# Start-up order of constants, weights and slot clearing, group-wise loading in the expert FFN, and the pacing of FFN work against the attention chunks

A Trainium2 kernel in Tile, reviewed for correctness before it was run.

## The reference

~~~python
import numpy as np
import jax
import jax.numpy as jnp
def _softmax(x, axis=-1):
    return jax.nn.softmax(x, axis=axis)
def _gelu(x):
    return jax.nn.gelu(x, approximate=True)
def _silu(x):
    return jax.nn.silu(x)
def _sigmoid(x):
    return jax.nn.sigmoid(x)
def _layernorm(x, axis=-1, eps=1e-05):
    m = jnp.mean(x, axis=axis, keepdims=True)
    v = jnp.var(x, axis=axis, keepdims=True)
    return (x - m) / jnp.sqrt(v + eps)
def _scatter_add(tgt, idx, src, axis=0):
    return tgt.at[idx].add(src)
def _segment_sum(src, seg, n):
    return jax.ops.segment_sum(src, seg, n)
kernel_name = 'mk_macaron_d1_jaxref_r4_be4fd2'
def setup_inputs(seed: int=0):
    np.random.seed(seed)
    _w = jnp.asarray
    def _L0_attn_setup():
        import jax, jax.numpy as jnp
        import numpy as np
        from jax.scipy.linalg import solve_triangular
        HID = 256
        H = 4
        D = HID // H
        P = H * D
        KW = 4
        C = 64
        EPS = 1e-05
        def _dwconv_silu(x, w):
            y = jax.lax.conv_general_dilated(x.transpose(0, 2, 1), w, window_strides=(1,), padding=[(KW - 1, 0)], feature_group_count=P, dimension_numbers=('NCH', 'OIH', 'NCH'))
            return jax.nn.silu(y).transpose(0, 2, 1)
        def _forward(x, Wq, Wk, Wv, Wb, conv_q_w, conv_k_w, conv_v_w, rms_w, Wo):
            B, L, _ = x.shape
            nc = L // C
            dt = x.dtype
            q = _dwconv_silu(x @ Wq, conv_q_w).reshape(B, L, H, D)
            k = _dwconv_silu(x @ Wk, conv_k_w).reshape(B, L, H, D)
            v = _dwconv_silu(x @ Wv, conv_v_w).reshape(B, L, H, D)
            q = q / jnp.linalg.norm(q, axis=-1, keepdims=True)
            k = k / jnp.linalg.norm(k, axis=-1, keepdims=True)
            beta = jax.nn.sigmoid(x @ Wb)
            def to_chunks(t):
                return t.transpose(0, 2, 1, 3).reshape(B, H, nc, C, D).transpose(2, 0, 1, 3, 4)
            Qc = to_chunks(q) * D ** (-0.5)
            Kc = to_chunks(k)
            Vc = to_chunks(v)
            Bc = beta.transpose(0, 2, 1).reshape(B, H, nc, C, 1).transpose(2, 0, 1, 3, 4)
            I32 = jnp.eye(C, dtype=jnp.float32)
            M = jnp.tril(jnp.ones((C, C), dt))
            def step(S, ch):
                Q, K, V, bt = ch
                Kb = K * bt
                Vb = V * bt
                A = jnp.eye(C, dtype=dt) + jnp.tril(jnp.einsum('bhcd,bhed->bhce', Kb, K), -1)
                T = solve_triangular(A.astype(jnp.float32), jnp.broadcast_to(I32, A.shape), lower=True).astype(dt)
                W = T @ Kb
                U = T @ Vb
                St = S.swapaxes(-1, -2)
                mid = U - W @ St
                O = Q @ St + jnp.einsum('bhcd,bhed->bhce', Q, K) * M @ mid
                S_new = S + mid.swapaxes(-1, -2) @ K
                return (S_new, O)
            S0 = jnp.zeros((B, H, D, D), dt)
            S, Os = jax.lax.scan(step, S0, (Qc, Kc, Vc, Bc))
            o = Os.transpose(1, 0, 3, 2, 4).reshape(B, L, H, D)
            o = o * jax.lax.rsqrt(jnp.mean(o * o, axis=-1, keepdims=True) + EPS) * rms_w
            o = o.reshape(B, L, P) @ Wo
            return (o, S)
        def _reference_tuple_inner(x, Wq, Wk, Wv, Wb, conv_q_w, conv_k_w, conv_v_w, rms_w, Wo):
            return _forward(x, Wq, Wk, Wv, Wb, conv_q_w, conv_k_w, conv_v_w, rms_w, Wo)
        key = jax.random.key(seed)
        ks = jax.random.split(key, 10)
        B, L = (4, 1024)
        f32 = jnp.float32
        return {'x': jax.random.normal(ks[0], (B, L, HID), f32), 'Wq': jax.random.normal(ks[1], (HID, P), f32) * 0.02, 'Wk': jax.random.normal(ks[2], (HID, P), f32) * 0.02, 'Wv': jax.random.normal(ks[3], (HID, P), f32) * 0.02, 'Wb': jax.random.normal(ks[4], (HID, H), f32) * 0.02, 'conv_q_w': jax.random.normal(ks[5], (P, 1, KW), f32) * 0.2, 'conv_k_w': jax.random.normal(ks[6], (P, 1, KW), f32) * 0.2, 'conv_v_w': jax.random.normal(ks[7], (P, 1, KW), f32) * 0.2, 'rms_w': jnp.ones((D,), f32), 'Wo': jax.random.normal(ks[8], (P, HID), f32) * 0.02}
    _L0_attn_in = _L0_attn_setup()
    def _L0_ffn_setup():
        import jax, jax.numpy as jnp
        import numpy as np
        TOP_K = 2
        key = jax.random.key(seed)
        k_x, k_g, k_w1, k_w2, k_w3 = jax.random.split(key, 5)
        B, S, D, H, E = (2, 128, 256, 128, 8)
        x = jax.random.normal(k_x, (B, S, D), dtype=jnp.float32)
        gate_w = jax.random.normal(k_g, (D, E), dtype=jnp.float32) * D ** (-0.5)
        w1 = jax.random.normal(k_w1, (E, D, H), dtype=jnp.float32) * 0.02
        w2 = jax.random.normal(k_w2, (E, H, D), dtype=jnp.float32) * 0.02
        w3 = jax.random.normal(k_w3, (E, D, H), dtype=jnp.float32) * 0.02
        return {'x': x, 'gate_w': gate_w, 'w1': w1, 'w2': w2, 'w3': w3}
    _L0_ffn_in = _L0_ffn_setup()
    _d = {'L0_attn_x': _L0_attn_in['x'], 'L0_attn_Wq': _L0_attn_in['Wq'], 'L0_attn_Wk': _L0_attn_in['Wk'], 'L0_attn_Wv': _L0_attn_in['Wv'], 'L0_attn_Wb': _L0_attn_in['Wb'], 'L0_attn_conv_q_w': _L0_attn_in['conv_q_w'], 'L0_attn_conv_k_w': _L0_attn_in['conv_k_w'], 'L0_attn_conv_v_w': _L0_attn_in['conv_v_w'], 'L0_attn_rms_w': _L0_attn_in['rms_w'], 'L0_attn_Wo': _L0_attn_in['Wo'], 'L0_ffn_gate_w': _L0_ffn_in['gate_w'], 'L0_ffn_w1': _L0_ffn_in['w1'], 'L0_ffn_w2': _L0_ffn_in['w2'], 'L0_ffn_w3': _L0_ffn_in['w3']}
    _x0 = _d['L0_attn_x']
    _d['L0_attn_x'] = jax.random.normal(jax.random.fold_in(jax.random.key(seed), 1), (2, 4096, 256), dtype=_x0.dtype)
    del _x0
    return _d
def reference(L0_attn_x, L0_attn_Wq, L0_attn_Wk, L0_attn_Wv, L0_attn_Wb, L0_attn_conv_q_w, L0_attn_conv_k_w, L0_attn_conv_v_w, L0_attn_rms_w, L0_attn_Wo, L0_ffn_gate_w, L0_ffn_w1, L0_ffn_w2, L0_ffn_w3):
    def _L0_attn_ref(x, Wq, Wk, Wv, Wb, conv_q_w, conv_k_w, conv_v_w, rms_w, Wo):
        import jax, jax.numpy as jnp
        import numpy as np
        from jax.scipy.linalg import solve_triangular
        HID = 256
        H = 4
        D = HID // H
        P = H * D
        KW = 4
        C = 64
        EPS = 1e-05
        def _dwconv_silu(x, w):
            y = jax.lax.conv_general_dilated(x.transpose(0, 2, 1), w, window_strides=(1,), padding=[(KW - 1, 0)], feature_group_count=P, dimension_numbers=('NCH', 'OIH', 'NCH'))
            return jax.nn.silu(y).transpose(0, 2, 1)
        def _forward(x, Wq, Wk, Wv, Wb, conv_q_w, conv_k_w, conv_v_w, rms_w, Wo):
            B, L, _ = x.shape
            nc = L // C
            dt = x.dtype
            q = _dwconv_silu(x @ Wq, conv_q_w).reshape(B, L, H, D)
            k = _dwconv_silu(x @ Wk, conv_k_w).reshape(B, L, H, D)
            v = _dwconv_silu(x @ Wv, conv_v_w).reshape(B, L, H, D)
            q = q / jnp.linalg.norm(q, axis=-1, keepdims=True)
            k = k / jnp.linalg.norm(k, axis=-1, keepdims=True)
            beta = jax.nn.sigmoid(x @ Wb)
            def to_chunks(t):
                return t.transpose(0, 2, 1, 3).reshape(B, H, nc, C, D).transpose(2, 0, 1, 3, 4)
            Qc = to_chunks(q) * D ** (-0.5)
            Kc = to_chunks(k)
            Vc = to_chunks(v)
            Bc = beta.transpose(0, 2, 1).reshape(B, H, nc, C, 1).transpose(2, 0, 1, 3, 4)
            I32 = jnp.eye(C, dtype=jnp.float32)
            M = jnp.tril(jnp.ones((C, C), dt))
            def step(S, ch):
                Q, K, V, bt = ch
                Kb = K * bt
                Vb = V * bt
                A = jnp.eye(C, dtype=dt) + jnp.tril(jnp.einsum('bhcd,bhed->bhce', Kb, K), -1)
                T = solve_triangular(A.astype(jnp.float32), jnp.broadcast_to(I32, A.shape), lower=True).astype(dt)
                W = T @ Kb
                U = T @ Vb
                St = S.swapaxes(-1, -2)
                mid = U - W @ St
                O = Q @ St + jnp.einsum('bhcd,bhed->bhce', Q, K) * M @ mid
                S_new = S + mid.swapaxes(-1, -2) @ K
                return (S_new, O)
            S0 = jnp.zeros((B, H, D, D), dt)
            S, Os = jax.lax.scan(step, S0, (Qc, Kc, Vc, Bc))
            o = Os.transpose(1, 0, 3, 2, 4).reshape(B, L, H, D)
            o = o * jax.lax.rsqrt(jnp.mean(o * o, axis=-1, keepdims=True) + EPS) * rms_w
            o = o.reshape(B, L, P) @ Wo
            return (o, S)
        def _reference_tuple_inner(x, Wq, Wk, Wv, Wb, conv_q_w, conv_k_w, conv_v_w, rms_w, Wo):
            return _forward(x, Wq, Wk, Wv, Wb, conv_q_w, conv_k_w, conv_v_w, rms_w, Wo)
        return _reference_tuple_inner(x, Wq, Wk, Wv, Wb, conv_q_w, conv_k_w, conv_v_w, rms_w, Wo)[0]
    def _L0_ffn_ref(x, gate_w, w1, w2, w3):
        import jax, jax.numpy as jnp
        import numpy as np
        TOP_K = 2
        B, S, D = x.shape
        E = gate_w.shape[1]
        xf = x.reshape(B * S, D)
        T = B * S
        logits = xf @ gate_w
        scores = jax.nn.softmax(logits, axis=-1)
        top_scores, top_idx = jax.lax.top_k(scores, TOP_K)
        scale = jnp.zeros((T, E), dtype=x.dtype).at[jnp.arange(T)[:, None], top_idx].set(top_scores)
        xs = scale.T[:, :, None] * xf[None, :, :]
        h = jax.nn.silu(jnp.einsum('etd,edh->eth', xs, w1)) * jnp.einsum('etd,edh->eth', xs, w3)
        y = jnp.einsum('eth,ehd->etd', h, w2)
        out = y.sum(axis=0)
        return out.reshape(B, S, D)
    x = L0_attn_x
    x = x + 0.5 * _L0_ffn_ref(_layernorm(x, axis=-1), L0_ffn_gate_w, L0_ffn_w1, L0_ffn_w2, L0_ffn_w3)
    x = x + _L0_attn_ref(_layernorm(x, axis=-1), L0_attn_Wq, L0_attn_Wk, L0_attn_Wv, L0_attn_Wb, L0_attn_conv_q_w, L0_attn_conv_k_w, L0_attn_conv_v_w, L0_attn_rms_w, L0_attn_Wo)
    x = x + 0.5 * _L0_ffn_ref(_layernorm(x, axis=-1), L0_ffn_gate_w, L0_ffn_w1, L0_ffn_w2, L0_ffn_w3)
    return x
_drawn_inputs = setup_inputs
def setup_inputs(seed=0):
    import zlib
    import numpy as np
    out = dict(_drawn_inputs(seed))
    spreads = {'L0_attn_rms_w': (1.0, 0.2)}
    factors = {'L0_ffn_gate_w': 8.0, 'L0_ffn_w1': 8.0, 'L0_ffn_w2': 8.0, 'L0_ffn_w3': 8.0}
    for name, (base, spread) in spreads.items():
        noise = np.random.default_rng([zlib.crc32(name.encode()), seed]).standard_normal(out[name].shape)
        drawn = base * np.exp(spread * noise) if base else spread * noise
        out[name] = jnp.asarray(drawn.astype(out[name].dtype))
    for name, factor in factors.items():
        out[name] = (out[name] * factor).astype(out[name].dtype)
    return out
~~~

## The kernel before

This version passed the check below.

~~~python
from contextlib import ExitStack
import concourse.bass as bass
import concourse.tile as tile
from concourse import mybir
from concourse.bass import ts
from concourse.masks import make_identity, make_upper_triangular
from concourse._compat import with_exitstack
F32 = mybir.dt.float32
I32 = mybir.dt.int32
U32 = mybir.dt.uint32
AF = mybir.ActivationFunctionType
ALU = mybir.AluOpType
AX = mybir.AxisListType
@with_exitstack
def kernel_body(
    ctx: ExitStack,
    tc: tile.TileContext,
    x: bass.AP,
    Wq: bass.AP,
    Wk: bass.AP,
    Wv: bass.AP,
    Wb: bass.AP,
    conv_q_w: bass.AP,
    conv_k_w: bass.AP,
    conv_v_w: bass.AP,
    rms_w: bass.AP,
    Wo: bass.AP,
    gate_w: bass.AP,
    w1: bass.AP,
    w2: bass.AP,
    w3: bass.AP,
    out: bass.AP,
):
    nc = tc.nc
    P = 128
    B, L, DM = x.shape
    KC = DM // P
    E, _, FH = w1.shape
    H = Wb.shape[1]
    D = DM // H
    NP = H // 2
    KW = conv_q_w.shape[2]
    NT = 4
    TB = NT * P
    EPS = 1e-5
    GB = 4
    GT = GB * NT
    NTL = (2 * GT * P + E * (P - 1)) // P
    NTL += NTL % 2
    P2 = 2 * P
    NH = B * H
    BP = B * NP
    NU = L // P2
    NS = NU // 2
    NG = NU // GB
    XB = 32
    NC = P // XB
    const = ctx.enter_context(tc.tile_pool(name="const", bufs=1))
    blk = ctx.enter_context(tc.tile_pool(name="blk", bufs=2))
    wk = ctx.enter_context(tc.tile_pool(name="wk", bufs=2))
    sm = ctx.enter_context(tc.tile_pool(name="sm", bufs=3))
    ps = ctx.enter_context(tc.tile_pool(name="ps", bufs=2, space=bass.MemoryType.PSUM))
    dram = ctx.enter_context(tc.tile_pool(name="dram", bufs=1, space=bass.MemoryType.DRAM))
    xv = x.rearrange("b (u t p) d -> u b p t d", p=P, t=2)
    ov = out.rearrange("b (u t p) d -> u b p t d", p=P, t=2)
    gate_sb = const.tile([P, KC, E], F32, name="gate_sb")
    nc.scalar.dma_start(gate_sb, gate_w.rearrange("(kc p) e -> p kc e", p=P))
    WROW = 2 * KC * FH + DM
    wcat = dram.tile([E * P, WROW], F32, name="wcat")
    wv = wcat.rearrange("(e p) c -> p e c", p=P)
    for i, w in enumerate((w1, w3)):
        for kc in range(KC):
            nc.scalar.dma_start(
                wv[:, :, ts(i * KC + kc, FH)], w[:, ts(kc, P), :].rearrange("e p f -> p e f")
            )
    nc.scalar.dma_start(wv[:, :, 2 * KC * FH :], w2.rearrange("e f d -> f e d"))
    wp_sb = const.tile([P, 3, KC, DM], F32, name="wp_sb")
    cw_sb = const.tile([P, 3 * KC, KW], F32, name="cw_sb")
    for i, (w, cw) in enumerate(((Wk, conv_k_w), (Wq, conv_q_w), (Wv, conv_v_w))):
        nc.scalar.dma_start(wp_sb[:, i], w.rearrange("(kc p) m -> p kc m", p=P))
        nc.scalar.dma_start(
            cw_sb[:, i * KC : (i + 1) * KC, :], cw.rearrange("(kc p) o j -> p kc (o j)", p=P)
        )
    wb_sb = const.tile([P, KC, H], F32, name="wb_sb")
    nc.scalar.dma_start(wb_sb, Wb.rearrange("(kc p) h -> p kc h", p=P))
    wo_sb = const.tile([P, KC, DM], F32, name="wo_sb")
    nc.scalar.dma_start(wo_sb, Wo.rearrange("(kc p) m -> p kc m", p=P))
    rw_sb = const.tile([P, 1], F32, name="rw_sb")
    for i in range(P // D):
        nc.scalar.dma_start(rw_sb[ts(i, D), :], rms_w.rearrange("(d o) -> d o", o=1))
    nc.vector.tensor_scalar_mul(wo_sb, wo_sb, rw_sb)
    ident = const.tile([P, P], F32, name="ident")
    make_identity(nc, ident)
    causal = const.tile([P, P], F32, name="causal")
    make_upper_triangular(nc, causal, val=1.0, diag=True)
    ones2 = const.tile([P, 2], F32, name="ones2")
    nc.gpsimd.memset(ones2, 0.0)
    for i in range(2):
        nc.gpsimd.memset(ones2[ts(i, D), i : i + 1], 1.0)
    iota_e = const.tile([P, E], F32, name="iota_e")
    iota_t = const.tile([P, NTL], F32, name="iota_t")
    iota_k = const.tile([P, GT], F32, name="iota_k")
    for tl, step in ((iota_e, 1), (iota_t, 1), (iota_k, P)):
        nc.gpsimd.iota(
            tl,
            pattern=[[step, tl.shape[1]]],
            base=0,
            channel_multiplier=0,
            allow_small_or_imprecise_dtypes=True,
        )
    before = const.tile([P, P], F32, name="before")
    make_upper_triangular(nc, before, val=1.0, diag=False)
    ones = const.tile([P, P], F32, name="ones")
    nc.gpsimd.memset(ones, 1.0)
    euler = const.tile([P, 1], F32, name="euler")
    nc.gpsimd.memset(euler, 2.718281828459045)
    reuler = const.tile([P, 1], F32, name="reuler")
    nc.gpsimd.memset(reuler, 0.36787944117144233)
    mhalf = const.tile([P, 1], F32, name="mhalf")
    nc.gpsimd.memset(mhalf, -0.5)
    half = const.tile([P, 1], F32, name="half")
    nc.gpsimd.memset(half, 0.5)
    S = const.tile([P, BP, P], F32, name="S")
    nc.gpsimd.memset(S, 0.0)
    carry = const.tile([P, 3 * KC, B, KW - 1], F32, name="carry")
    nc.gpsimd.memset(carry, 0.0)
    XT = [const.tile([P, NH, P], F32, name=f"XT_{i}") for i in range(2)]
    X = [const.tile([P, NH, 2 * XB], F32, name=f"X_{i}") for i in range(2)]
    for tl in XT + X:
        nc.gpsimd.memset(tl, 0.0)
    slots = [dram.tile([NTL * P, DM], F32, name=f"slots_{i}") for i in range(2)]
    made = [dram.tile([NTL * P, DM], F32, name=f"made_{i}") for i in range(2)]
    zero = const.tile([P, DM], F32, name="zero")
    nc.vector.memset(zero, 0.0)
    for s in slots:
        for i in range(NTL // 4):
            nc.sync.dma_start(
                s[ts(i, 4 * P), :].rearrange("(p r) d -> p r d", p=P),
                zero.unsqueeze(1).to_broadcast([P, 4, DM]),
            )
    Ld, gd, Xd, XTd = (
        [dram.tile([P, w], F32, name=f"{n}_{i}") for i in range(2)]
        for n, w in (("Ld", XB * XB), ("gd", XB), ("Xd", XB * XB), ("XTd", XB * XB))
    )
    mid1, mid2 = {}, {}
    def mm(o, lhsT, rhs, start=True, stop=True):
        nc.tensor.matmul(o, lhsT=lhsT, rhs=rhs, start=start, stop=stop)
    def rows(d):
        return d.rearrange("(a p) d -> p a d", p=P)
    def load(src, u, name):
        xt = blk.tile([P, NT, DM], F32, tag="x", name=f"x_{name}", bufs=6)
        if src is None:
            for b in range(B):
                nc.sync.dma_start(xt[:, ts(b, 2), :], xv[u, b])
        else:
            nc.sync.dma_start(xt, rows(src[u]))
        return xt
    def layernorm_T(xt, u):
        st = sm.tile([P, NT, 6], F32, tag="st", name=f"st_{u}")
        mv = sm.tile([P, NT, 2], F32, tag="mv", name=f"mv_{u}")
        for t in range(NT):
            nc.vector.bn_stats(st[:, t, :], xt[:, t, :])
        for t in range(NT):
            nc.vector.bn_aggr(mv[:, t, :], st[:, t, :])
        ve = sm.tile([P, NT], F32, tag="ve", name=f"ve_{u}")
        nc.vector.tensor_scalar_add(ve, mv[:, :, 1], EPS)
        rs = sm.tile([P, NT], F32, tag="rs", name=f"rs_{u}")
        nc.gpsimd.tensor_tensor(rs, ve, mhalf.to_broadcast([P, NT]), ALU.pow)
        xn = blk.tile([P, NT, DM], F32, tag="xn", name=f"xn_{u}", bufs=3)
        for t in range(NT):
            nc.vector.tensor_scalar(
                xn[:, t, :], xt[:, t, :], mv[:, t, 0:1], rs[:, t : t + 1], ALU.subtract, ALU.mult
            )
        xT = blk.tile([P, KC, TB], F32, tag="xn", name=f"xT_{u}", bufs=3)
        for kc in range(KC):
            pt = ps.tile([P, TB], F32, tag="tr", name=f"ptx_{u}_{kc}")
            for t in range(NT):
                nc.tensor.transpose(pt[:, ts(t, P)], xn[:, t, ts(kc, P)], ident)
            if kc % 2 == 0:
                nc.scalar.copy(xT[:, kc, :], pt)
            else:
                nc.vector.tensor_copy(xT[:, kc, :], pt)
        return mv, rs, xT
    def route(xt, i, pk, mk, u):
        mv, rs, xT = layernorm_T(xt, u)
        plg = ps.tile([P, NT, E], F32, tag="y", name=f"plg_{u}")
        for t in range(NT):
            for kc in range(KC):
                mm(plg[:, t, :], xT[:, kc, ts(t, P)], gate_sb[:, kc, :], kc == 0, kc == KC - 1)
        mx = sm.tile([P, NT], F32, tag="mx", name=f"mx_{u}")
        nc.vector.tensor_reduce(mx, plg, AX.X, ALU.max)
        lx = sm.tile([P, NT, E], F32, tag="lx", name=f"lx_{u}")
        nc.vector.tensor_tensor(
            lx, plg, mx.unsqueeze(2).to_broadcast([P, NT, E]), ALU.subtract
        )
        ex = sm.tile([P, NT, E], F32, tag="ex", name=f"ex_{u}")
        nc.gpsimd.tensor_tensor(
            ex.rearrange("p t e -> p (t e)"),
            euler.to_broadcast([P, NT * E]),
            lx.rearrange("p t e -> p (t e)"),
            ALU.pow,
        )
        se = sm.tile([P, NT], F32, tag="se", name=f"se_{u}")
        nc.vector.tensor_reduce(se, ex, AX.X, ALU.add)
        rse = sm.tile([P, NT], F32, tag="rse", name=f"rse_{u}")
        nc.vector.reciprocal(rse, se)
        m8 = sm.tile([P, NT, 8], F32, tag="m8", name=f"m8_{u}")
        i8 = sm.tile([P, NT, 8], U32, tag="i8", name=f"i8_{u}")
        for t in range(NT):
            nc.vector.max(m8[:, t, :], ex[:, t, :])
            nc.vector.max_index(i8[:, t, :], m8[:, t, :], ex[:, t, :])
        i2 = sm.tile([P, NT, 2], F32, tag="i2", name=f"i2_{u}")
        nc.vector.tensor_copy(i2, i8[:, :, 0:2])
        nc.vector.tensor_tensor(
            pk[:, ts(i, NT)],
            iota_e.unsqueeze(1).unsqueeze(1).to_broadcast([P, NT, 2, E]),
            i2.unsqueeze(3).to_broadcast([P, NT, 2, E]),
            ALU.is_equal,
        )
        nc.vector.tensor_tensor(
            mk[:, ts(i, NT), :], pk[:, ts(i, NT), 0, :], pk[:, ts(i, NT), 1, :], ALU.add
        )
        sc = sm.tile([P, NT, 2], F32, tag="sc", name=f"sc_{u}", bufs=GB + 1)
        nc.vector.tensor_tensor(
            sc, m8[:, :, 0:2], rse.unsqueeze(2).to_broadcast([P, NT, 2]), ALU.mult
        )
        nc.vector.tensor_tensor(sc, sc, rs.unsqueeze(2).to_broadcast([P, NT, 2]), ALU.mult)
        bi = sm.tile([P, NT, 2], F32, tag="bi", name=f"bi_{u}", bufs=GB + 1)
        nc.vector.scalar_tensor_tensor(
            bi, sc, -1.0, mv[:, :, 0:1].to_broadcast([P, NT, 2]), ALU.mult, ALU.mult
        )
        return sc, bi
    def place(pk, mk, u):
        run = sm.tile([P, GT + 1, E], F32, tag="run", name=f"run_{u}", bufs=2)
        nc.vector.memset(run[:, 0, :], 0.0)
        for t in range(GT):
            nc.vector.tensor_tensor(run[:, t + 1, :], run[:, t, :], mk[:, t, :], ALU.add)
        pr = ps.tile([P, GT + 1, E], F32, tag="y", name=f"pr_{u}")
        prf = pr.rearrange("p t e -> p (t e)")
        mm(prf, before, mk.rearrange("p t e -> p (t e)"), True, False)
        mm(prf, ones, run.rearrange("p t e -> p (t e)"), False, True)
        over = sm.tile([P, E, GT], F32, tag="over", name=f"over_{u}", bufs=1)
        nc.vector.tensor_tensor(
            over,
            pr[:, GT, :].unsqueeze(2).to_broadcast([P, E, GT]),
            iota_k.unsqueeze(1).to_broadcast([P, E, GT]),
            ALU.is_gt,
        )
        nt = sm.tile([P, E], F32, tag="nt", name=f"nt_{u}")
        nc.vector.tensor_reduce(nt, over, AX.X, ALU.add)
        end = sm.tile([P, E], F32, tag="end", name=f"end_{u}")
        nc.vector.tensor_tensor_scan(end, ones[:, 0:E], nt, 0.0, ALU.mult, ALU.add)
        ended = sm.tile([P, NTL, E], F32, tag="ended", name=f"ended_{u}", bufs=1)
        nc.vector.tensor_tensor(
            ended,
            end.unsqueeze(1).to_broadcast([P, NTL, E]),
            iota_t.unsqueeze(2).to_broadcast([P, NTL, E]),
            ALU.is_le,
        )
        te = sm.tile([P, NTL], F32, tag="te", name=f"te_{u}", bufs=2)
        nc.vector.tensor_reduce(te, ended, AX.X, ALU.add)
        tei = sm.tile([P, NTL], I32, tag="tei", name=f"tei_{u}", bufs=2)
        nc.vector.tensor_scalar_min(tei, te, float(E - 1))
        base = sm.tile([P, E], F32, tag="base", name=f"base_{u}")
        nc.vector.tensor_tensor(base, end, nt, ALU.subtract)
        nc.vector.tensor_scalar_mul(base, base, float(P))
        at = sm.tile([P, GT, E], F32, tag="atr", name=f"atr_{u}", bufs=2)
        nc.vector.tensor_tensor(
            at, pr[:, 0:GT, :], base.unsqueeze(1).to_broadcast([P, GT, E]), ALU.add
        )
        for k in range(2):
            nc.vector.tensor_tensor(pk[:, :, k, :], pk[:, :, k, :], at, ALU.mult)
        sl = sm.tile([P, GT, 2], F32, tag="sl", name=f"sl_{u}", bufs=2)
        nc.vector.tensor_reduce(sl, pk, AX.X, ALU.add)
        sli = sm.tile([P, GT, 2], I32, tag="sli", name=f"sli_{u}", bufs=3)
        nc.vector.tensor_copy(sli, sl)
        return sli, tei
    def ffn(g, src, dst, par, name):
        pk = sm.tile([P, GT, 2, E], F32, tag="pk", name=f"pk_{name}", bufs=1)
        mk = sm.tile([P, GT + 1, E], F32, tag="mk", name=f"mk_{name}", bufs=1)
        nc.vector.memset(mk[:, GT, :], 0.0)
        xs, terms = [], []
        for i in range(GB):
            xs.append(load(src, g * GB + i, f"{name}_{i}"))
            terms.append(route(xs[i], i, pk, mk, f"{name}_{i}"))
            yield 3.0
        sli, tei = place(pk, mk, name)
        put = []
        for t in range(GT):
            for k in range(2):
                sc, bi = terms[t // NT]
                row = wk.tile([P, DM], F32, tag="row", name=f"row_{name}_{t}_{k}", bufs=3)
                nc.scalar.activation(
                    row,
                    xs[t // NT][:, t % NT, :],
                    AF.Identity,
                    scale=sc[:, t % NT, k : k + 1],
                    bias=bi[:, t % NT, k : k + 1],
                )
                ins = nc.gpsimd.indirect_dma_start(
                    out=slots[par],
                    out_offset=bass.IndirectOffsetOnAxis(ap=sli[:, t, k : k + 1], axis=0),
                    in_=row,
                    in_offset=None,
                )
                for other in put:
                    tc.declare_no_dep(ins.ins, other, reason="slots are disjoint")
                put.append(ins.ins)
            if t % NT == NT - 1:
                yield 0.5
        for j in range(NTL // 2):
            v = f"{name}_{j}"
            we = []
            for i in range(2):
                r = nc.sync.value_load(
                    tei[0:1, 2 * j + i : 2 * j + i + 1], min_val=0, max_val=E - 1
                )
                w_i = wk.tile([P, WROW], F32, tag="we", name=f"we_{v}_{i}", bufs=3)
                nc.sync.dma_start(w_i, wcat[bass.ds(r * P, P), :])
                we.append(w_i)
            xi = wk.tile([P, 2, DM], F32, tag="xi", name=f"xi_{v}", bufs=2)
            nc.sync.dma_start(
                xi, slots[par][ts(j, 2 * P), :].rearrange("(i p) d -> p i d", p=P)
            )
            pt = ps.tile([P, 2, KC, P], F32, tag="tr", name=f"pxi_{v}")
            for i in range(2):
                for kc in range(KC):
                    nc.tensor.transpose(pt[:, i, kc, :], xi[:, i, ts(kc, P)], ident)
            xT = wk.tile([P, 2, KC, P], F32, tag="xiT", name=f"xiT_{v}")
            if j % 2 == 0:
                nc.scalar.copy(xT, pt)
            else:
                nc.vector.tensor_copy(xT, pt)
            p13 = ps.tile([FH, 2, 2, P], F32, tag="fa", name=f"p13_{v}")
            for w in range(2):
                for i in range(2):
                    for kc in range(KC):
                        mm(
                            p13[:, w, i, :],
                            we[i][:, ts(w * KC + kc, FH)],
                            xT[:, i, kc, :],
                            kc == 0,
                            kc == KC - 1,
                        )
            hs = wk.tile([FH, 2, P], F32, tag="hs", name=f"hs_{v}")
            nc.scalar.activation(hs, p13[:, 0], AF.Silu)
            nc.vector.tensor_tensor(hs, p13[:, 1], hs, ALU.mult)
            py = ps.tile([P, 2, DM], F32, tag="fa", name=f"py_{v}")
            for i in range(2):
                mm(py[:, i, :], hs[:, i, :], we[i][:, 2 * KC * FH :])
            yo = wk.tile([P, 2, DM], F32, tag="yo", name=f"yo_{v}")
            if j % 2 == 0:
                nc.vector.tensor_copy(yo, py)
            else:
                nc.scalar.copy(yo, py)
            nc.sync.dma_start(
                made[par][ts(j, 2 * P), :].rearrange("(i p) d -> p i d", p=P), yo
            )
            yield 3.2
        for i in range(GB):
            u = g * GB + i
            xt = load(src, u, f"{name}_{i}r")
            for a in range(NT):
                for k in range(2):
                    got = wk.tile([P, DM], F32, tag="row", name=f"got_{name}_{i}_{a}_{k}", bufs=3)
                    nc.gpsimd.indirect_dma_start(
                        out=got,
                        out_offset=None,
                        in_=made[par],
                        in_offset=bass.IndirectOffsetOnAxis(
                            ap=sli[:, i * NT + a, k : k + 1], axis=0
                        ),
                    )
                    nc.vector.scalar_tensor_tensor(
                        xt[:, a, :], got, 0.5, xt[:, a, :], ALU.mult, ALU.add
                    )
            if dst is None:
                for b in range(B):
                    nc.sync.dma_start(ov[u, b], xt[:, ts(b, 2), :])
            else:
                dst[u] = dram.tile([NT * P, DM], F32, name=f"mid1_{u}")
                nc.sync.dma_start(rows(dst[u]), xt)
            yield 0.5
    FFN_COST = GB * 4.0 + NTL // 2 * 3.2
    ks, qs, vs, nks, nqs = {}, {}, {}, {}, {}
    Ls = {}
    def project(u):
        v = f"a{u}"
        par = u // 2 % 2
        _, _, xT = layernorm_T(load(mid1, u, v), v)
        yield 1.0
        pb = ps.tile([P, 2, B, H], F32, tag="y", name=f"pb_{v}")
        for t in range(2):
            for b in range(B):
                for kc in range(KC):
                    mm(
                        pb[:, t, b, :],
                        xT[:, kc, ts(2 * b + t, P)],
                        wb_sb[:, kc, :],
                        kc == 0,
                        kc == KC - 1,
                    )
        bl = sm.tile([P, 2 * NH], F32, tag="bl", name=f"bl_{v}")
        nc.vector.tensor_copy(bl, pb.rearrange("p t b h -> p (t b h)"))
        eb = sm.tile([P, 2, NH], F32, tag="eb", name=f"eb_{v}")
        nc.gpsimd.tensor_tensor(
            eb.rearrange("p t h -> p (t h)"), reuler.to_broadcast([P, 2 * NH]), bl, ALU.pow
        )
        yield 1.7
        pn = ps.tile([P, 2, 2, B, H], F32, tag="y", name=f"pn_{v}")
        for i, (at, name) in enumerate(((ks, "k"), (qs, "q"), (vs, "v"))):
            at[u] = blk.tile([P, NP, B, P2], F32, tag=name, name=f"{name}_{u}", bufs=3)
            for pr in range(NP):
                c = i * NP + pr
                pj = ps.tile([P, B, P2], F32, tag="fa", name=f"pj_{v}_{c}")
                for kc in range(KC):
                    mm(
                        pj.rearrange("p b t -> p (b t)"),
                        wp_sb[:, i, kc, ts(pr, P)],
                        xT[:, kc, :],
                        kc == 0,
                        kc == KC - 1,
                    )
                pre = wk.tile([P, B, KW - 1 + P2], F32, tag="pre", name=f"pre_{v}_{c}")
                nc.gpsimd.tensor_copy(pre[:, :, 0 : KW - 1], carry[:, c])
                nc.scalar.copy(pre[:, :, KW - 1 :], pj)
                nc.gpsimd.tensor_copy(carry[:, c], pre[:, :, P2:])
                cv = wk.tile([P, B, P2], F32, tag="cv", name=f"cv_{v}_{c}")
                nc.scalar.activation(cv, pj, AF.Copy, scale=cw_sb[:, c, KW - 1 : KW])
                for j in range(KW - 1):
                    nc.vector.scalar_tensor_tensor(
                        cv, pre[:, :, j : j + P2], cw_sb[:, c, j : j + 1], cv, ALU.mult, ALU.add
                    )
                y = at[u][:, pr]
                nc.scalar.activation(y, cv, AF.Silu)
                if i < 2:
                    sq = wk.tile([P, B, P2], F32, tag="sq", name=f"sq_{v}_{c}")
                    nc.gpsimd.tensor_tensor(sq, y, y, ALU.mult)
                    for t in range(2):
                        for b in range(B):
                            mm(pn[:, t, i, b, ts(pr, 2)], sq[:, b, ts(t, P)], ones2)
                yield 2.5
        nk2 = sm.tile([P, 2, NH], F32, tag="nk2", name=f"nk2_{v}")
        nc.vector.tensor_copy(nk2, pn[:, :, 0].rearrange("p t b h -> p t (b h)"))
        nqs[u] = sm.tile([P, 2, NH], F32, tag="nq", name=f"nq_{v}", bufs=4)
        nc.vector.tensor_scalar_mul(
            nqs[u], pn[:, :, 1].rearrange("p t b h -> p t (b h)"), float(D) * EPS
        )
        nks[u] = sm.tile([P, 2, NH], F32, tag="nk", name=f"nk_{v}", bufs=4)
        nc.gpsimd.tensor_tensor(
            nks[u].rearrange("p t h -> p (t h)"),
            nk2.rearrange("p t h -> p (t h)"),
            half.to_broadcast([P, 2 * NH]),
            ALU.pow,
        )
        gk = sm.tile([P, 2, NH], F32, tag="gk", name=f"gk_{v}")
        nc.vector.scalar_tensor_tensor(gk, eb, 1.0, nk2, ALU.add, ALU.mult)
        nc.vector.reciprocal(gk, gk)
        pgt = ps.tile([NH, 2, P], F32, tag="y", name=f"pgt_{v}")
        for t in range(2):
            nc.tensor.transpose(pgt[:, t, :], gk[:, t, :], ident)
        gt = sm.tile([NH, 2, P], F32, tag="gt", name=f"gt_{v}", bufs=2)
        nc.vector.tensor_copy(gt, pgt)
        for t in range(2):
            nc.scalar.dma_start(
                gd[par][ts(u % 2 * 2 + t, NC * NH), :].rearrange("(c q) r -> q c r", q=NH),
                gt[:, t, :].rearrange("q (c r) -> q c r", r=XB),
            )
        yield 0.3
    def gram(n, t):
        k = ks[2 * n + t // 2]
        o = t % 2 * P
        l = blk.tile([P, BP, 2, P], F32, tag="L", name=f"L_{n}_{t}", bufs=5)
        pg = [ps.tile([P, BP, P], F32, tag="at", name=f"pg_{n}_{t}_{j}") for j in range(2)]
        for b in range(B):
            for pr in range(NP):
                for j in range(2):
                    kj = k[ts(j, D), pr, b, o : o + P]
                    mm(pg[j][:, b * NP + pr, :], kj, kj)
        for j in range(2):
            nc.scalar.copy(l[:, :, j, :], pg[j])
        l = l.rearrange("p a j c -> p (a j) c")
        for c in range(NC):
            nc.scalar.dma_start(
                Ld[n % 2][ts(t * NC + c, NH), :].rearrange("q (r c) -> r q c", c=XB),
                l[ts(c, XB), :, ts(c, XB)],
            )
        Ls[n, t] = l
    def substitute(n):
        lb = blk.tile([P, XB, XB], F32, tag="lb", name=f"lb_{n}", bufs=1)
        nc.sync.dma_start(lb.rearrange("p r c -> p (r c)"), Ld[n % 2])
        g = sm.tile([P, XB], F32, tag="g", name=f"g_{n}", bufs=1)
        nc.sync.dma_start(g, gd[n % 2])
        y = blk.tile([P, XB, XB], F32, tag="yb", name=f"yb_{n}", bufs=1)
        yf = y.rearrange("p r c -> p (r c)")
        nc.gpsimd.memset(yf, 0.0)
        nc.vector.tensor_copy(yf[:, 0 : XB * XB : XB + 1], g)
        nc.vector.tensor_tensor(
            lb, lb, g.unsqueeze(2).to_broadcast([P, XB, XB]), ALU.mult
        )
        for i in range(XB - 1):
            h, w = XB - 1 - i, i + 1
            z = blk.tile([P, XB * XB // 4], F32, tag="z", name=f"z_{n}_{i}")
            zv = z[:, 0 : h * w].rearrange("p (r c) -> p r c", c=w)
            nc.vector.tensor_tensor(
                zv,
                lb[:, w:, i : i + 1].to_broadcast([P, h, w]),
                y[:, i : i + 1, 0:w].to_broadcast([P, h, w]),
                ALU.mult,
            )
            nc.vector.tensor_tensor(y[:, w:, 0:w], y[:, w:, 0:w], zv, ALU.subtract)
            if i % 4 == 3:
                yield 0.5
        yt = blk.tile([P, XB, XB], F32, tag="lb", name=f"yt_{n}", bufs=1)
        nc.vector.tensor_copy(yt, y.rearrange("p r c -> p c r"))
        nc.sync.dma_start(Xd[n % 2], yf)
        nc.sync.dma_start(XTd[n % 2], yt.rearrange("p r c -> p (r c)"))
        yield 0.5
    def inverse(n, t):
        v = f"{n}_{t}"
        xt, xx, l = XT[t % 2], X[t % 2], Ls.pop((n, t))
        for c in range(NC):
            s = ts(t * NC + c, NH)
            nc.sync.dma_start(
                xt[ts(c, XB), :, ts(c, XB)], XTd[n % 2][s, :].rearrange("q (r c) -> r q c", c=XB)
            )
            if c < 3:
                nc.sync.dma_start(
                    xx[ts(c, XB), :, ts(c % 2, XB)],
                    Xd[n % 2][s, :].rearrange("q (r c) -> r q c", c=XB),
                )
        pm = wk.tile([P, NH, XB], F32, tag="pm", name=f"pm_{v}")
        pp = [ps.tile([P, NH, XB], F32, tag="at", name=f"pp_{v}_{a}") for a in range(2)]
        fst = [slice(2 * XB * a, 2 * XB * a + XB) for a in range(2)]
        snd = [slice(2 * XB * a + XB, 2 * XB * (a + 1)) for a in range(2)]
        for q in range(NH):
            for a in range(2):
                mm(pp[a][fst[a], q, :], l[snd[a], q, fst[a]], xt[snd[a], q, snd[a]])
        for a in range(2):
            nc.scalar.activation(pm[fst[a]], pp[a][fst[a]], AF.Copy, scale=-1.0)
        px = [ps.tile([P, NH, XB], F32, tag="at", name=f"px_{v}_{a}") for a in range(2)]
        for q in range(NH):
            for a in range(2):
                mm(px[a][fst[a], q, :], xx[fst[a], q, 0:XB], pm[fst[a], q, :])
        for q in range(NH):
            mm(px[0][snd[0], q, :], pm[fst[0], q, :], xx[fst[0], q, 0:XB])
        nc.vector.tensor_copy(xx[snd[0], :, 0:XB], px[0][snd[0]])
        for a in range(2):
            nc.vector.tensor_copy(xt[fst[a], :, snd[a]], px[a][fst[a]])
        yield 3.0
        lo, hi = slice(0, 2 * XB), slice(2 * XB, P)
        pq = ps.tile([P, NH, 2 * XB], F32, tag="at", name=f"pq_{v}")
        for q in range(NH):
            mm(pq[lo, q, :], l[hi, q, lo], xt[hi, q, hi])
        pw = wk.tile([2 * XB, NH, 2 * XB], F32, tag="pw", name=f"pw_{v}", bufs=1)
        nc.scalar.activation(pw, pq[lo], AF.Copy, scale=-1.0)
        pz = ps.tile([P, NH, 2 * XB], F32, tag="at", name=f"pz_{v}")
        for q in range(NH):
            mm(pz[lo, q, :], xx[lo, q, :], pw[:, q, :])
        nc.vector.tensor_copy(xt[lo, :, hi], pz[lo])
        yield 2.0
    def advance(n, t):
        v = f"{n}_{t}"
        u, o = 2 * n + t // 2, t % 2 * P
        k, q, vv = ks[u], qs[u], vs[u]
        nk, nq = nks[u][:, t % 2, :], nqs[u][:, t % 2, :]
        tok = slice(o, o + P)
        at = wk.tile([P, BP, 2, P], F32, tag="at", name=f"at_{v}", bufs=1)
        pa = [ps.tile([P, BP, P], F32, tag="at", name=f"pa_{v}_{j}") for j in range(2)]
        for b in range(B):
            for pr in range(NP):
                for j in range(2):
                    h = ts(j, D)
                    mm(pa[j][:, b * NP + pr, :], k[h, pr, b, tok], q[h, pr, b, tok])
        for j in range(2):
            nc.vector.tensor_tensor(
                at[:, :, j, :], pa[j], causal.unsqueeze(1).to_broadcast([P, BP, P]), ALU.mult
            )
        at = at.rearrange("p a j c -> p (a j) c")
        pk_ = ps.tile([P, BP, P], F32, tag="tr", name=f"pk_{v}")
        pv = ps.tile([P, BP, P], F32, tag="tr", name=f"pv_{v}")
        for b in range(B):
            for pr in range(NP):
                nc.tensor.transpose(pk_[:, b * NP + pr, :], k[:, pr, b, tok], ident)
        for b in range(B):
            for pr in range(NP):
                nc.tensor.transpose(pv[:, b * NP + pr, :], vv[:, pr, b, tok], ident)
        kt = wk.tile([P, BP, P], F32, tag="kt", name=f"kt_{v}", bufs=1)
        nc.scalar.copy(kt, pk_)
        r = wk.tile([P, NH, D], F32, tag="r", name=f"r_{v}")
        nc.vector.tensor_tensor(
            r,
            pv.rearrange("p a (j d) -> p (a j) d", d=D),
            nk.unsqueeze(2).to_broadcast([P, NH, D]),
            ALU.mult,
        )
        yield 3.0
        pks = ps.tile([P, BP, P], F32, tag="y", name=f"pks_{v}")
        for b in range(B):
            for pr in range(NP):
                a = b * NP + pr
                mm(pks[:, a, :], k[:, pr, b, tok], S[:, a, :])
        nc.vector.tensor_tensor(
            r, r, pks.rearrange("p a (j d) -> p (a j) d", d=D), ALU.subtract
        )
        pmid = ps.tile([P, NH, D], F32, tag="y", name=f"pmid_{v}")
        for h in range(NH):
            mm(pmid[:, h, :], XT[t % 2][:, h, :], r[:, h, :])
        mid = wk.tile([P, NH, D], F32, tag="mid", name=f"mid_{v}", bufs=1)
        nc.scalar.copy(mid, pmid)
        po = ps.tile([P, NH, D], F32, tag="y", name=f"po_{v}")
        for b in range(B):
            for pr in range(NP):
                a = b * NP + pr
                mm(
                    po[:, ts(a, 2), :].rearrange("p j d -> p (j d)"),
                    q[:, pr, b, tok],
                    S[:, a, :],
                    True,
                    False,
                )
                for j in range(2):
                    h = 2 * a + j
                    mm(po[:, h, :], at[:, h, :], mid[:, h, :], False, j == 1)
        pds = ps.tile([P, BP, P], F32, tag="y", name=f"pds_{v}")
        for a in range(BP):
            mm(
                pds[:, a, :],
                kt[:, a, :],
                mid[:, ts(a, 2), :].rearrange("p j d -> p (j d)"),
            )
        for j in range(2):
            s_j = S[ts(j, D), :, ts(j, D)]
            nc.vector.tensor_tensor(s_j, s_j, pds[ts(j, D), :, ts(j, D)], ALU.add)
        yield 6.0
        o1 = wk.tile([P, NH, D], F32, tag="o1", name=f"o1_{v}", bufs=1)
        nc.scalar.copy(o1, po)
        osq = wk.tile([P, NH, D], F32, tag="on", name=f"osq_{v}")
        nc.scalar.activation(osq, po, AF.Square)
        ms = sm.tile([P, NH], F32, tag="ms", name=f"ms_{v}")
        nc.vector.tensor_reduce(ms, osq, AX.X, ALU.add)
        nc.vector.scalar_tensor_tensor(ms, ms, 1.0 / D, nq, ALU.mult, ALU.add)
        rr = sm.tile([P, NH], F32, tag="rr", name=f"rr_{v}")
        nc.gpsimd.tensor_tensor(rr, ms, mhalf.to_broadcast([P, NH]), ALU.pow)
        on = wk.tile([P, NH, D], F32, tag="on", name=f"on_{v}")
        nc.gpsimd.tensor_tensor(on, o1, rr.unsqueeze(2).to_broadcast([P, NH, D]), ALU.mult)
        onp = on.rearrange("p (a j) d -> p a (j d)", j=2)
        pt = ps.tile([P, BP, P], F32, tag="tr", name=f"pto_{v}")
        for a in range(BP):
            nc.tensor.transpose(pt[:, a, :], onp[:, a, :], ident)
        oT = wk.tile([P, BP, P], F32, tag="oT", name=f"oT_{v}", bufs=1)
        nc.scalar.copy(oT, pt)
        xr = wk.tile([P, B, DM], F32, tag="xr", name=f"xr_{v}")
        src = rows(mid1[u])
        for b in range(B):
            nc.sync.dma_start(xr[:, b, :], src[:, 2 * b + t % 2, :])
        py = ps.tile([P, B, DM], F32, tag="y", name=f"pyo_{v}")
        for b in range(B):
            for pr in range(NP):
                mm(py[:, b, :], oT[:, b * NP + pr, :], wo_sb[:, pr, :], pr == 0, pr == NP - 1)
        nc.vector.tensor_tensor(xr, xr, py, ALU.add)
        if t % 2 == 0:
            mid2[u] = dram.tile([NT * P, DM], F32, name=f"mid2_{u}")
        dst = rows(mid2[u])
        for b in range(B):
            nc.sync.dma_start(dst[:, 2 * b + t % 2, :], xr[:, b, :])
        yield 2.5
    PROJECT_COST, GRAM_COST, SUB_COST, CHUNK_COST = 18.0, 1.8, 4.0, 16.5
    def fronts(n, half):
        if n < NS:
            yield from project(2 * n + half)
            for t in range(2):
                gram(n, 2 * half + t)
                yield GRAM_COST
            if half:
                yield from substitute(n)
    def backs(n, half):
        if n >= 0:
            if not half:
                yield from inverse(n, 0)
                yield from inverse(n, 1)
                yield from advance(n, 0)
                yield from advance(n, 1)
            else:
                yield from inverse(n, 2)
                yield from inverse(n, 3)
                yield from advance(n, 2)
                yield from advance(n, 3)
    def weave(*streams):
        todo = [[0.0, cost, s] for cost, s in streams]
        while todo:
            i = min(range(len(todo)), key=lambda i: todo[i][0] / todo[i][1])
            try:
                todo[i][0] += next(todo[i][2])
            except StopIteration:
                del todo[i]
    done = [0.0]
    def share(stream, upto):
        while done[0] < upto:
            c = next(stream)
            done[0] += c
            yield c
    def ffns(which):
        for i, (g, second) in enumerate(which):
            if second:
                yield from ffn(g, mid2, None, i % 2, f"b{g}")
            else:
                yield from ffn(g, None, mid1, i % 2, f"a{g}")
    order = [(0, 0), (1, 0), (2, 0), (0, 1), (3, 0), (1, 1), (2, 1), (3, 1)]
    stream = ffns(order)
    weave((FFN_COST, share(stream, FFN_COST)))
    each = FFN_COST * (len(order) - 2) / (2 * (NS + 1))
    for n in range(-1, NS):
        for part in range(2):
            weave(
                (2 * CHUNK_COST, backs(n, part)),
                (PROJECT_COST + 2 * GRAM_COST + part * SUB_COST, fronts(n + 1, part)),
                (each, share(stream, FFN_COST + each * (2 * n + part + 3))),
            )
    weave((FFN_COST, stream))
_INS = [
    "L0_attn_x",
    "L0_attn_Wq",
    "L0_attn_Wk",
    "L0_attn_Wv",
    "L0_attn_Wb",
    "L0_attn_conv_q_w",
    "L0_attn_conv_k_w",
    "L0_attn_conv_v_w",
    "L0_attn_rms_w",
    "L0_attn_Wo",
    "L0_ffn_gate_w",
    "L0_ffn_w1",
    "L0_ffn_w2",
    "L0_ffn_w3",
]
_OUTS = [((2, 4096, 256), "float32")]
def kernel(**inputs):
    import numpy as _np
    import concourse.bacc as _bacc
    import concourse.tile as _tile
    from concourse import mybir as _mybir
    from concourse.bass_utils import run_bass_kernel_spmd as _run
    nc = _bacc.Bacc("TRN2", target_bir_lowering=False, num_devices=1)
    arrays, args = {}, []
    for name in _INS:
        a = _np.ascontiguousarray(inputs[name])
        arrays[f"in_{name}_dram"] = a
        args.append(
            nc.dram_tensor(
                f"in_{name}_dram", a.shape, _mybir.dt.from_np(a.dtype), kind="ExternalInput"
            ).ap()
        )
    for i, (shape, dtype) in enumerate(_OUTS):
        dt = _mybir.dt.from_np(_np.dtype(dtype))
        args.append(nc.dram_tensor(f"out_{i}_dram", shape, dt, kind="ExternalOutput").ap())
    with _tile.TileContext(nc) as tc:
        kernel_body(tc, *args)
    r = _run(nc, [arrays], core_ids=[0])
    got = tuple(r.results[0][f"out_{i}_dram"] for i in range(len(_OUTS)))
    return got[0]
~~~

## The change

The change shortens start-up. Constants are built before the weight DMAs, and the zeroing of the scatter slots moves off the sync queue into the first two FFN groups, issued from GpSimd after routing. Each FFN group now loads its four token blocks together, so the loads overlap the routing. A table `upto` replaces the uniform FFN pacing: the first step (n=-1) gets more FFN work, the next two get less, and seven of the eight groups are traced by the end of the loop.

~~~diff
--- before.py
+++ after.py
@@ -64,32 +64,8 @@
     xv = x.rearrange("b (u t p) d -> u b p t d", p=P, t=2)
     ov = out.rearrange("b (u t p) d -> u b p t d", p=P, t=2)
     gate_sb = const.tile([P, KC, E], F32, name="gate_sb")
     nc.scalar.dma_start(gate_sb, gate_w.rearrange("(kc p) e -> p kc e", p=P))
-    WROW = 2 * KC * FH + DM
-    wcat = dram.tile([E * P, WROW], F32, name="wcat")
-    wv = wcat.rearrange("(e p) c -> p e c", p=P)
-    for i, w in enumerate((w1, w3)):
-        for kc in range(KC):
-            nc.scalar.dma_start(
-                wv[:, :, ts(i * KC + kc, FH)], w[:, ts(kc, P), :].rearrange("e p f -> p e f")
-            )
-    nc.scalar.dma_start(wv[:, :, 2 * KC * FH :], w2.rearrange("e f d -> f e d"))
-    wp_sb = const.tile([P, 3, KC, DM], F32, name="wp_sb")
-    cw_sb = const.tile([P, 3 * KC, KW], F32, name="cw_sb")
-    for i, (w, cw) in enumerate(((Wk, conv_k_w), (Wq, conv_q_w), (Wv, conv_v_w))):
-        nc.scalar.dma_start(wp_sb[:, i], w.rearrange("(kc p) m -> p kc m", p=P))
-        nc.scalar.dma_start(
-            cw_sb[:, i * KC : (i + 1) * KC, :], cw.rearrange("(kc p) o j -> p kc (o j)", p=P)
-        )
-    wb_sb = const.tile([P, KC, H], F32, name="wb_sb")
-    nc.scalar.dma_start(wb_sb, Wb.rearrange("(kc p) h -> p kc h", p=P))
-    wo_sb = const.tile([P, KC, DM], F32, name="wo_sb")
-    nc.scalar.dma_start(wo_sb, Wo.rearrange("(kc p) m -> p kc m", p=P))
-    rw_sb = const.tile([P, 1], F32, name="rw_sb")
-    for i in range(P // D):
-        nc.scalar.dma_start(rw_sb[ts(i, D), :], rms_w.rearrange("(d o) -> d o", o=1))
-    nc.vector.tensor_scalar_mul(wo_sb, wo_sb, rw_sb)
     ident = const.tile([P, P], F32, name="ident")
     make_identity(nc, ident)
     causal = const.tile([P, P], F32, name="causal")
     make_upper_triangular(nc, causal, val=1.0, diag=True)
@@ -127,15 +103,39 @@
     XT = [const.tile([P, NH, P], F32, name=f"XT_{i}") for i in range(2)]
     X = [const.tile([P, NH, 2 * XB], F32, name=f"X_{i}") for i in range(2)]
     for tl in XT + X:
         nc.gpsimd.memset(tl, 0.0)
+    WROW = 2 * KC * FH + DM
+    wcat = dram.tile([E * P, WROW], F32, name="wcat")
+    wv = wcat.rearrange("(e p) c -> p e c", p=P)
+    for i, w in enumerate((w1, w3)):
+        for kc in range(KC):
+            nc.scalar.dma_start(
+                wv[:, :, ts(i * KC + kc, FH)], w[:, ts(kc, P), :].rearrange("e p f -> p e f")
+            )
+    nc.scalar.dma_start(wv[:, :, 2 * KC * FH :], w2.rearrange("e f d -> f e d"))
+    wp_sb = const.tile([P, 3, KC, DM], F32, name="wp_sb")
+    cw_sb = const.tile([P, 3 * KC, KW], F32, name="cw_sb")
+    for i, (w, cw) in enumerate(((Wk, conv_k_w), (Wq, conv_q_w), (Wv, conv_v_w))):
+        nc.scalar.dma_start(wp_sb[:, i], w.rearrange("(kc p) m -> p kc m", p=P))
+        nc.scalar.dma_start(
+            cw_sb[:, i * KC : (i + 1) * KC, :], cw.rearrange("(kc p) o j -> p kc (o j)", p=P)
+        )
+    wb_sb = const.tile([P, KC, H], F32, name="wb_sb")
+    nc.scalar.dma_start(wb_sb, Wb.rearrange("(kc p) h -> p kc h", p=P))
+    wo_sb = const.tile([P, KC, DM], F32, name="wo_sb")
+    nc.scalar.dma_start(wo_sb, Wo.rearrange("(kc p) m -> p kc m", p=P))
+    rw_sb = const.tile([P, 1], F32, name="rw_sb")
+    for i in range(P // D):
+        nc.scalar.dma_start(rw_sb[ts(i, D), :], rms_w.rearrange("(d o) -> d o", o=1))
+    nc.vector.tensor_scalar_mul(wo_sb, wo_sb, rw_sb)
     slots = [dram.tile([NTL * P, DM], F32, name=f"slots_{i}") for i in range(2)]
     made = [dram.tile([NTL * P, DM], F32, name=f"made_{i}") for i in range(2)]
     zero = const.tile([P, DM], F32, name="zero")
     nc.vector.memset(zero, 0.0)
-    for s in slots:
+    def clear(s):
         for i in range(NTL // 4):
-            nc.sync.dma_start(
+            nc.gpsimd.dma_start(
                 s[ts(i, 4 * P), :].rearrange("(p r) d -> p r d", p=P),
                 zero.unsqueeze(1).to_broadcast([P, 4, DM]),
             )
     Ld, gd, Xd, XTd = (
@@ -274,17 +274,20 @@
         nc.vector.tensor_reduce(sl, pk, AX.X, ALU.add)
         sli = sm.tile([P, GT, 2], I32, tag="sli", name=f"sli_{u}", bufs=3)
         nc.vector.tensor_copy(sli, sl)
         return sli, tei
-    def ffn(g, src, dst, par, name):
+    def ffn(g, src, dst, par, fresh, name):
         pk = sm.tile([P, GT, 2, E], F32, tag="pk", name=f"pk_{name}", bufs=1)
         mk = sm.tile([P, GT + 1, E], F32, tag="mk", name=f"mk_{name}", bufs=1)
         nc.vector.memset(mk[:, GT, :], 0.0)
         xs, terms = [], []
         for i in range(GB):
             xs.append(load(src, g * GB + i, f"{name}_{i}"))
+        for i in range(GB):
             terms.append(route(xs[i], i, pk, mk, f"{name}_{i}"))
             yield 3.0
+        if fresh:
+            clear(slots[par])
         sli, tei = place(pk, mk, name)
         put = []
         for t in range(GT):
             for k in range(2):
@@ -702,21 +705,22 @@
             yield c
     def ffns(which):
         for i, (g, second) in enumerate(which):
             if second:
-                yield from ffn(g, mid2, None, i % 2, f"b{g}")
+                yield from ffn(g, mid2, None, i % 2, i < 2, f"b{g}")
             else:
-                yield from ffn(g, None, mid1, i % 2, f"a{g}")
+                yield from ffn(g, None, mid1, i % 2, i < 2, f"a{g}")
     order = [(0, 0), (1, 0), (2, 0), (0, 1), (3, 0), (1, 1), (2, 1), (3, 1)]
     stream = ffns(order)
     weave((FFN_COST, share(stream, FFN_COST)))
-    each = FFN_COST * (len(order) - 2) / (2 * (NS + 1))
+    upto = [1.0, 2.0, 2.5, 3.0] + [3.0 + (i + 1) * 4 / (NS - 2) for i in range(NS - 2)]
     for n in range(-1, NS):
+        each = upto[n + 2] - upto[n + 1]
         for part in range(2):
             weave(
                 (2 * CHUNK_COST, backs(n, part)),
                 (PROJECT_COST + 2 * GRAM_COST + part * SUB_COST, fronts(n + 1, part)),
-                (each, share(stream, FFN_COST + each * (2 * n + part + 3))),
+                (FFN_COST * each / 2, share(stream, FFN_COST * (upto[n + 1] + (part + 1) * each / 2))),
             )
     weave((FFN_COST, stream))
 _INS = [
     "L0_attn_x",
~~~

## The check

The check is the build for the chip, then a run in the instruction-level simulator with its race detector on. The run must end, and the outputs must be finite and agree with the reference within bounds. The ways it can end:

A. it passes
B. a data race: two accesses to the same memory (SBUF, PSUM or DRAM) that nothing orders, a PSUM bank conflict among them
C. a semaphore race: a wait that different increments can meet, or an increment or clear that is not ordered with a wait and can change what the wait sees
D. deadlock or hang: instructions wait on each other for ever, whether the build finds the cycle, the simulator stops, or the run times out
E. NaN or inf turns up in an output or on the way
F. wrong values: finite, but they differ from the reference by more than the check allows
G. a read of memory that was never written or still holds another tile's data, or an access out of bounds
H. the build refuses the kernel: no space, an operand or instruction that the hardware rules do not allow, or a check of the builder such as low-precision accumulation
I. the chip stops the program with an error

## The review, before the run

**Sizes.** NTL=40, NU=16, NS=8, GB=4. One `ffn` yields 4·3.0 + 4·0.5 + 20·3.2 + 4·0.5 = 80, and `FFN_COST` is exactly 80.0. `upto` = 1, 2, 2.5, 3, 3.67, 4.33, 5, 5.67, 6.33, 7.

**Slot clearing: safe.** The clears precede the scatters in the trace and write the same `slots[par]`. `declare_no_dep` names only entries of `put`, which are scatters. The first scatter waits for the clears, and later ones follow on the same GpSimd queue. Both parities are cleared (`i < 2`). The zero-step source is the one used before.

**Moved weights: safe.** `wcat`, `wp_sb`, `cw_sb` and `wo_sb` are still traced before any use.

**Slots of tag "x": safe.** Six buffers hold four group tiles plus a `project` tile. Each is released by work that needs no "x" tile beyond these.

**mid1: safe.** Groups 0 to 3 finish at 1, 2, 3 and 5 units. `project` first needs them at n=-1, 1, 3 and 5, whose starting levels are 1, 2.5, 3.67 and 5.

**PSUM, matmul groups, shapes: unchanged.**

**mid2: least trust.** The loop `xs.append(load(src, g * GB + i, ...))` now traces all four loads before the first route. Group (0,1) therefore needs all of `mid2[0..3]` at its first step; before, that step needed only `mid2[0]`. `mid2[3]` is created by `advance(1,2)`, and its other half (`2 * b + t % 2` with t=3) is written only in the last segment of `advance(1,3)`. Group (0,1) must not start before n=1, part 1 has drained.

The gate is `while done[0] < upto`, with `done` a running float sum. The double 3.2 is 3.2 + 0.4·2^-51. Following the rounding:
- After group 0, `done` is 80 + 2·2^-46.
- In group 1, above 128, each 3.2 loses 0.4·2^-45. The group ends at 160 − 2·2^-45.
- Group 2 loses another 8·2^-45 and ends at 240 − 10·2^-45.

The limit at n=1, part 1 is 80·(2.5+0.5) = 240.0 exactly. `done` is about 2.8e-13 short, so `share` takes one more step, and that step opens group (0,1).

Where that step falls in `weave`:
- Part 0 has limit 220 and stops at 222 (218.8 is below it).
- Part 1 therefore yields only 18 of its declared cost 20 before the extra step, a fraction of 0.900.
- `backs(1,1)` has cumulative costs 3, 5, 8, 10, 13, 19, 21.5, 24.5, 30.5, 33 over 33. Before its last segment it stands at 30.5/33 = 0.924.
- `fronts` passes 0.902 and then waits.

The minimum is `share`, so the load of `mid2[3]` is traced before `advance(1,3)` stores its rows. The dictionary entry exists, so there is no KeyError. The dependency tracker orders the load after the t=2 stores and makes the t=3 stores wait for the load. The DMA `nc.sync.dma_start(xt, rows(src[u]))` thus reads 256 of the 512 rows of a fresh DRAM tile that nothing has written.

The same happens for `mid2[15]`. At n=7, part 1 the limit is 560 and `done` is 560 − 3·2^-43. The share fraction is 24.4/26.67 = 0.915, again below 0.924.

The old kernel had the same float overshoot, but the extra step loaded only `mid2[0]` or `mid2[12]`, already complete.

Never-written memory is NaN in the simulator. The unwritten rows go straight into `bn_stats` and routing. The report may name the read or the NaN; the cause is the read.

Chances: A 6%, B 4%, C 1%, D 3%, E 33%, F 5%, G 45%, H 2%, I 1%.

Forecast: G.

## The result

The version produced NaN or inf.

~~~text
NonfiniteError: mid2_3_7566 has 65536 nan elements, 50%
~~~

## The repair

A later version passed the same check. Against the failing version:

~~~diff
--- before.py
+++ after.py
@@ -699,7 +699,7 @@
                 del todo[i]
     done = [0.0]
     def share(stream, upto):
-        while done[0] < upto:
+        while done[0] < upto - 1.0:
             c = next(stream)
             done[0] += c
             yield c
~~~

## Why

**The message.** `mid2[u]` is a DRAM tile of `[NT * P, DM]`, which is 512 × 256 = 131072 elements. Half of that is 65536, or 256 rows. `advance` fills the tile in two visits: the store `nc.sync.dma_start(dst[:, 2 * b + t % 2, :], xr[:, b, :])` writes 128-row blocks 0 and 2 when t is even, and 1 and 3 when t is odd. The report of 50% NaN in `mid2_3` fits a tile read after the t=2 visit of n=1 and before the t=3 visit. Memory that was never written holds NaN in the simulator.

**How the read got in front.** Two things combine.

- The loads moved into their own loop, `xs.append(load(src, g * GB + i, f"{name}_{i}"))`. The first step of group (0,1) now traces loads of `mid2[0]` to `mid2[3]`. Before, that step loaded only `mid2[0]`, and `mid2[3]` came three yields later.
- The gate `while done[0] < upto:` compares a rounded sum with an exact limit. At n=1, part 1 the limit is 80·(2.5 + 0.5) = 240.0, exactly where group (0,1) begins. The many additions of 3.2 leave `done` a few 1e-13 below 240, so one more step is taken.

**Where that step lands.** Part 0 of n=1 stops at 222. Part 1 spends five steps of 3.2 and four of 0.5, which is 18 of a declared 20, a fraction of 0.900. `backs(1, 1)` stands at 30.5/33 = 0.924 before its last segment, and `fronts` at 23.1/25.6 = 0.902. `weave` takes the lowest, so the loads are traced before the last segment of `advance(1,3)`, which holds the missing stores.

Tile orders accesses as they are traced. The t=3 stores are therefore made to follow the load, and no wait can bring the data in first.

**The repair.** `while done[0] < upto - 1.0:` makes the limit 239 at that point. Group 2 ends in half steps: 238.5, then just under 239, then 239.5, where the share stops. Its last half step and the opening of group (0,1) move to the first `weave` call for n=2 (part 0). By then the call for n=1, part 1 has drained `backs(1, 1)`, so all rows of `mid2[3]` have been stored in code order. The limit of 560 at n=7, part 1 becomes 559 in the same way, so `mid2[15]` is loaded only in the final `weave`.

This cures the read-before-write; it does not merely quiet the check. It remains a margin on a cost counter and is not a test that the tile is complete. Other costs or group sizes would need the count again. Putting the load back beside its `route` would also keep `mid2[3]` out of the opening step; not run.

The moved weight DMAs, `clear` and its GpSimd queue, and the `fresh` flag are unchanged in the later version that passed, which speaks against their having a part in the failure.

**Not settled.** The run stopped at `mid2_3`, so the second site, `mid2[15]`, rests on arithmetic alone. The message does not name the instruction; the load DMA is inferred. The value of `done` was not printed.

## On a chip

Yes: the code orders the load before the stores of those 256 rows, so a chip too would feed whatever that DRAM held into routing and the second FFN, and the output of at least those 256 rows would be wrong unless that DRAM happened to hold the right values. This rests on the code; nothing shown says what unwritten DRAM holds on a chip, so the values might be finite there and give no warning.

## The review in hindsight

The review named the cause exactly: `mid2[3]` loaded one step early through the float shortfall, with 256 of its 512 rows unwritten. The step that decided it was following the rounding of 3.2 up to the limit of 240.0, and then comparing 0.900 with 0.924 inside `weave`, instead of accepting that equal totals meant equal positions. The tool's 65536 elements and 50% agree with that row count.

It chose another letter, G, while giving E 33%. Its own sentence "Never-written memory is NaN in the simulator" pointed to E. `mid2_3` is a fresh DRAM tile under its own name, so its bytes did not belong to an earlier tile. What remained was the NaN fill, which the tool reports as a non-finite value in that tensor. The review left this open with "The report may name the read or the NaN" and settled on the cause in place of the symptom.

## What to carry to other kernels

When trace order is set by cost counters, treat every producer and consumer that meet at the same total as unordered until the exact step is counted, float rounding and the one-step overshoot of a `while done < limit` loop included. Tile orders accesses in the order they are traced, so a reader traced before its writer reads what the memory held before that write, however many waits are generated. Hoisting loads out of a loop with yields moves the last load forward by all the yields it skips; check that its source is complete at the new place.
